# A change to a kernel

A Trainium2 kernel in raw Bass for eight cores. Each change is traced through the code before it is run; then its result is given, and at the end why.

## The inputs

From the reference program:

~~~python
kernel_name = 'mk_xattn_seq_d2_seqx_r4_d8e294'
~~~

The reference program's inputs, by name, type and shape, before any split over the cores:

~~~text
x: float32 [8, 256, 512]
ctx_2048: float32 [8, 256, 512]
L0_xattn_Wq: float32 [32, 256]
L0_xattn_bq: float32 [32]
L0_xattn_Wk: float32 [32, 256]
L0_xattn_bk: float32 [32]
L0_xattn_Wv: float32 [256, 256]
L0_xattn_bv: float32 [256]
L1_xattn_ln1_w: float32 [512]
L1_xattn_ln1_b: float32 [512]
L1_xattn_ln2_w: float32 [512]
L1_xattn_ln2_b: float32 [512]
L1_xattn_maa_x: float32 [512]
L1_xattn_maa_w1: float32 [512, 160]
L1_xattn_maa_w2: float32 [5, 32, 512]
L1_xattn_maa_stack: float32 [1, 5, 512]
L1_xattn_time_decay: float32 [512]
L1_xattn_td_w1: float32 [512, 64]
L1_xattn_td_w2: float32 [64, 512]
L1_xattn_u: float32 [32, 16, 1]
L1_xattn_Wr: float32 [512, 512]
L1_xattn_Wk: float32 [512, 512]
L1_xattn_Wv: float32 [512, 512]
L1_xattn_Wg: float32 [512, 512]
L1_xattn_Wo: float32 [512, 512]
L1_xattn_gn_w: float32 [512]
L1_xattn_gn_b: float32 [512]
L1_xattn_ffn_maa_k: float32 [512]
L1_xattn_ffn_maa_r: float32 [512]
L1_xattn_Wfk: float32 [512, 512]
L1_xattn_Wfr: float32 [512, 512]
L1_xattn_Wfv: float32 [512, 512]
~~~

## The kernel

This version passes the check below. Parts that the changes do not touch are left out, as marked.

~~~python
from contextlib import ExitStack
import concourse.bass as bass
from concourse import mybir
ALU = mybir.AluOpType
ACT = mybir.ActivationFunctionType
AX_X = mybir.AxisListType.X
F32 = mybir.dt.float32
NCORES = 8
P = 128
TOK, E = 256, 512
NH = 2
T = TOK // NH
NT = E // P
DQ = 32
H, D = 32, 16
SL = E // P
G = D // SL
DM, DD = 32, 64
NMIX = 5
# ... lines 20 to 30 stand in the diff
VECS = ["ln1_w", "ln1_b", "maa_x", "time_decay", "u", "gn_w", "gn_b", "ln2_w", "ln2_b", "ffn_k", "ffn_r"]
IDENT0 = 0
BV0 = IDENT0 + P
VEC0 = BV0 + NH
MAA0 = VEC0 + len(VECS) * SL
CONST_W = MAA0 + NMIX * SL
# ... lines 37 to 45 stand in the diff
_INS = ["wqk", "bqk", "ctx", "x", "wv", "consts", "heads", "state", "maa_w1", "maa_w2", "td_w1", "td_w2",
        "Wv", "Wk", "Wr", "Wg", "Wo", "Wfk", "Wfr", "Wfv"]
def xattn_rwkv_kernel(nc, io, out_dram):
    with ExitStack() as ctx:
        def sb(name, *shape):
# ... lines 51 to 57 stand in the diff
        consts = sb("consts", P, CONST_W)
        heads = sb("heads", P, HEADS_W)
        state_in = sb("state_in", P, STATE_W)
        maa_w1 = sb("maa_w1", P, SL, NMIX * DM)
        maa_w2a = sb("maa_w2a", P, SL, P)
# ... lines 63 to 69 left out
        vecs = {n: consts[:, VEC0 + i * SL:VEC0 + (i + 1) * SL] for i, n in enumerate(VECS)}
# ... lines 71 to 76 left out
        wait_col = sb("wait_col", P, 1)
        x_in, ctx_in = sb("x_in", P, NH, E), sb("ctx_in", P, NH, E)
        th_ffn = sb("th_ffn", P, NH, E)
# ... lines 80 to 84 left out
        inv_diag = sb("inv_diag", P, NT, P)
        x_res = sb("x_res", P, NH, E)
        xn = sb("xn", P, NH, E)
        ln_stat, ln_mv, ln_var, ln_rstd = sb("ln_stat", P, NH, 6), sb("ln_mv", P, NH, 2), sb("ln_var", P, NH), sb("ln_rstd", P, NH)
        xa, sx = sb("xa", P, SL, ROW), sb("sx", P, SL, TOK)
        h_a = sb("h_a", P, TOK)
        low_act = sb("low_act", DD + DM, TOK)
# ... lines 92 to 100 stand in the diff
        bonus = exp_T[:, 0:2, :].rearrange("p a (c t) -> p (a c) t", t=TOK)
        bonus_v = exp_T[:, 2:4, :].rearrange("p a (c t) -> p (a c) t", t=TOK)
# ... lines 103 to 110 stand in the diff
        xn2 = xn
        xc, sx2 = xa, sx
        xk2, xr2 = ctx_in[:, :, :].rearrange("p a (c t) -> p (a c) t", t=TOK), x_in[:, :, :].rearrange("p a (c t) -> p (a c) t", t=TOK)
# ... lines 114 to 125 stand in the diff
        def slots(ps):
            return ps[:, :].rearrange("p (s t) -> p s t", t=T)
        def toks(h):
            return slice(h * T, (h + 1) * T)
        w_qk, ctx_landed, w_bqk, w_v0, w_const, w_heads, w_state, w_mix = (sem(n) for n in [
            "w_qk", "ctx_landed", "w_bqk", "w_v0", "w_const", "w_heads", "w_state", "w_mix"])
        x_landed = [sem(f"x{c}_landed") for c in range(NH)]
        w_landed = {n: sem(f"{n}_landed") for n in ["Wv", "Wk", "Wr", "Wg", "Wo", "Wfk", "Wfr", "Wfv"]}
        spread_ready = sem("spread_ready")
        vrep_landed = [sem(f"vrep{gp}_landed") for gp in range(G // GP)]
        out_stored = sem("out_stored")
        consts_set = sem("consts_set")
        q_filled, k_filled, q_ready, k_ready_a, v0_filled, vT_ready = sem("q_filled"), sem("k_filled"), sem("q_ready"), sem("k_ready_a"), sem("v0_filled"), sem("vT_ready")
        scores_filled, max_ready, exp_ready, sum_inv_ready = sem("scores_filled"), sem("max_ready"), sem("exp_ready"), sem("sum_inv_ready")
        attn_ready, attnT_filled = sem("attn_ready"), sem("attnT_filled")
        attnT_ready = [sem(f"attnT{n}_ready") for n in range(NT)]
        attn_filled, x_mid_ready = sem("attn_filled"), sem("x_mid_ready")
# ... lines 143 to 157 stand in the diff
        mean_filled, centred, sq_ready, var_filled, gstd_ready, grstd_ready = (sem(n) for n in [
            "mean_filled", "centred", "sq_ready", "var_filled", "gstd_ready", "grstd_ready"])
        weighted, normed, gated, wo_filled, x1_ready = (sem(n) for n in ["weighted", "normed", "gated", "wo_filled", "x1_ready"])
        gate_b_ready, wfk_x_ready = sem("gate_b_ready"), sem("wfk_x_ready")
        sx2_scaled = sem("sx2_scaled")
        shift_diff_ready, shift_filled, sx2_first_ready = sem("shift_diff_ready"), sem("shift_filled"), sem("sx2_first_ready")
        neg_mean2_ready, mean2_scaled = sem("neg_mean2_ready"), sem("mean2_scaled")
        stat2_ready, mv2_ready, lvar2_ready, lrstd2_ready, xn2_ready = (sem(n) for n in [
            "stat2_ready", "mv2_ready", "lvar2_ready", "lrstd2_ready", "xn2_ready"])
        fk1_filled = sem("fk1_filled")
# ... lines 168 to 181 stand in the diff
            return bank[FRONT_BANKS[h, use]]
        def filled(h, use):
            return AT[h, use] + 1
# ... lines 185 to 190 stand in the diff
        @block.sync
        def _(sp):
            def load(dst, src, s):
                sp.dma_start(dst, src).then_inc(s, 16)
# ... lines 195 to 224 left out
        W_MIX = 16 * 5
        CONSTS_SET = 4
        @block.tensor
        def _(pe):
            mm = nc.tensor.matmul
# ... lines 230 to 237 left out
            def attention_scores():
# ... lines 239 to 250 left out
                for n in range(NT):
                    rows = slice(n * DQ, (n + 1) * DQ)
# ... lines 253 to 276 left out
            def claim(h, use):
                ps = FRONT_BANKS[h, use]
                before = [u for u in FRONT[:AT[h, use]] if FRONT_BANKS[u] == ps]
                if before:
                    pe.wait_ge(*drained(*before[-1]))
                return bank[ps]
            def front_xnT(h):
# ... lines 284 to 287 left out
                last.then_inc(front_filled, 1)
            def front_w1_first():
                pe.wait_ge(w_mix, W_MIX)
# ... lines 291 to 294 left out
                last.then_inc(front_filled, 1)
            def front_w1_gate():
                ps = claim(0, "w1b")
                for s in range(SL):
                    last = mm(ps[DD:DD + DM, 0:T], maa_w1[:, s, P:NMIX * DM], xx[:, s, :], start=(s == 0), stop=(s == SL - 1))
# ... lines 300 to 315 stand in the diff
                if h > 0 or f == MIX_G:
                    pe.wait_ge(hb_ready, h + 1)
                ps = slots(claim(h, f"m{f}"))
                lo = f * DM % P
                w2, hid = (maa_w2a, h_a) if f * DM < P else (maa_w2b, h_b)
                for s in range(SL):
                    last = mm(ps[:, s, :], w2[lo:lo + DM, s, :], hid[lo:lo + DM, toks(h)], start=True, stop=True)
                last.then_inc(front_filled, 1)
            def project(h, use, name, f, outs=range(SL), last_part=True):
# ... lines 325 to 330 left out
                if last_part:
                    last.then_inc(front_filled, 1)
# ... lines 333 to 338 left out
            def td_hidden(h):
# ... lines 340 to 345 left out
                last.then_inc(front_filled, 1)
            def td_out(h):
                pe.wait_ge(tw_ready, h + 1)
# ... lines 349 to 351 left out
                last.then_inc(front_filled, 1)
            def wkv_bonus(h):
                pe.wait_ge(w_heads, 16)
                pe.wait_ge(bonus_ready, h + 1)
                for s in range(SL):
                    last = mm(head_bank[:, 0:T], head_sum, bonus[:, s, toks(h)], start=(s == 0), stop=(s == SL - 1))
# ... lines 358 to 369 stand in the diff
                pe.wait_ge(bonus_v_ready, h + 1)
                mm(reduce_bank[:, :], ident, bonus_v[:, :, toks(h)], start=False, stop=False)
            def head_means(h, src, ready, ps, done):
                for s in range(SL):
                    pe.wait_ge(ready, h * SL + s // PAIR * PAIR + PAIR)
                    last = mm(ps, head_mean, src[:, s, toks(h)], start=(s == 0), stop=(s == SL - 1))
                last.then_inc(done, 1)
            def token_sum(ps, x, w, slots_of, first, last, cols=slice(0, E)):
                for s in slots_of:
                    done = mm(ps[:, cols], x[:, s], w[:, s, cols], start=(first and s == slots_of[0]), stop=(last and s == slots_of[-1]))
# ... lines 380 to 387 stand in the diff
                pe.wait_ge(w_landed["Wo"], 16)
                pe.wait_ge(gate_b_ready, (h + 1) * SL)
                token_sum(wo_bank, gate_b[:, :, toks(h)], w_tok["Wo"], slots_of, False, False, cols)
            def back_wo(h):
# ... lines 392 to 395 left out
            def back_xcT(h):
                pe.wait_ge(xn2_ready, h + 1)
                for s in range(SL):
                    last = nc.tensor.transpose(slots(xcT_bank)[:, s, :], xn2[:, h, s * P:(s + 1) * P], ident)
# ... lines 400 to 406 stand in the diff
            def back_fk(outs):
                pe.wait_ge(w_landed["Wfk"], 16)
                ps = slots(claim(0, "fk"))
                pe.wait_ge(xc_ready, 1 + SL)
                for o in outs:
                    for w, x in ((w_proj["Wfk"], xc[:, :, 1:HROW]), (wfk_x, sx2[:, :, toks(0)])):
                        if o == 0 and w is wfk_x:
                            pe.wait_ge(sx2_ready, SL)
# ... lines 415 to 418 left out
                if outs[-1] == SL - 1:
                    last.then_inc(front_filled, 1)
            def back_fk_by_slot():
                for s in range(SL):
                    pe.wait_ge(xk2_ready, s + 1)
                    for o in range(SL):
                        if s == 0 and o == 0:
                            pe.wait_ge(relu_ready, 1)
                        last = mm(fk_bank[o][:, 0:T], w_proj["Wfk"][:, s, o, :], xk2[:, s, toks(1)], start=(s == 0), stop=(s == SL - 1))
                        if s == SL - 1:
# ... lines 429 to 434 stand in the diff
                pe.wait_ge(w_landed["Wfv"], 16)
                pe.wait_ge(kk_ready, (h + 1) * SL)
# ... lines 437 to 442 stand in the diff
                if slots_of[-1] == SL - 1:
                    last.then_inc(fv_filled, 1)
            pe.wait_ge(consts_set, 1)
# ... lines 446 to 528 left out
        def _(dve):
# ... lines 530 to 558 left out
            def normalise(dst, h, mean, inv_std, done):
                v.tensor_scalar(dst[:, h, :].rearrange("p (s g h) -> p h g s", s=SL, g=G), x_res[:, h, :].rearrange("p (h g s) -> p h g s", s=SL, g=G),
                                mean, inv_std, ALU.subtract, ALU.mult).then_inc(done, 1)
            def front_ln(h):
# ... lines 563 to 567 left out
                v.tensor_scalar(ln_var[:, h:h + 1], ln_mv[:, h, 1:2], EPS, None, ALU.add).then_inc(lvar_ready, 1)
# ... lines 569 to 571 left out
            def front_tokens(h):
                dve.wait_ge(w_const, 16)
                dve.wait_ge(xa_prev_ready, 1)
                for s in range(SL):
                    now = xa[:, s, h * T + 1:(h + 1) * T + 1]
                    dve.wait_ge(xa_ready, s + 1)
# ... lines 578 to 587 stand in the diff
                else:
                    dve.wait_ge(front_filled, filled(h, f"m{f}"))
                    ps = slots(front_bank(h, f"m{f}"))
                    for s in range(SL):
                        last = v.scalar_tensor_tensor(xm[f][:, s, :], ps[:, s, :], maa_stack[:, f, s:s + 1], sx[:, s, toks(h)], ALU.add, ALU.mult)
                    last.then_inc(mixed[f], 1)
                if h > 0 and f == MIX_W:
                    return
                dve.wait_ge(mixed[f], h + 1)
                v.tensor_tensor(xm[f][:, :, :], xm[f][:, :, :], xa[:, :, h * T + 1:(h + 1) * T + 1], ALU.add).then_inc(xm_ready[f], 1)
            def wkv_bonus(h):
                dve.wait_ge(k_ready, KEYS_READY[h])
                dve.wait_ge(ru_ready, (h + 1) * SL)
                v.tensor_tensor(bonus[:, :, toks(h)], bonus[:, :, toks(h)], k_sb[:, :, toks(h)], ALU.mult).then_inc(bonus_ready, 1)
            def wkv_bonus_v(h):
# ... lines 603 to 646 stand in the diff
                m_row = mean_of.unsqueeze(1).to_broadcast([P, PAIR, T])
                for q in range(0, SL, PAIR):
                    v.tensor_tensor(y[:, q:q + PAIR, toks(h)], y[:, q:q + PAIR, toks(h)], m_row, ALU.subtract).then_inc(centred, PAIR)
            def back_weight(h):
                dve.wait_ge(gate_w_ready, (h + 1) * SL)
                dve.wait_ge(centred, (h + 1) * SL)
                v.tensor_tensor(yw[:, :, toks(h)], y[:, :, toks(h)], gate_w[:, :, toks(h)], ALU.mult).then_inc(weighted, 1)
            def back_scale(h):
# ... lines 655 to 659 left out
                for s in range(0, SL, step):
                    r_row = rstd[:, toks(h)].unsqueeze(1).to_broadcast([P, step, T])
                    v.tensor_tensor(yw[:, s:s + step, toks(h)], yw[:, s:s + step, toks(h)], r_row, ALU.mult).then_inc(normed, step)
# ... lines 663 to 673 left out
            def back_keys(h):
                for s in range(SL):
                    now, n = xc[:, s, h * T + 1:(h + 1) * T + 1], h * SL + s + 1
# ... lines 677 to 680 left out
            def back_receptance(h):
                now = xc[:, :, h * T + 1:(h + 1) * T + 1]
                if h == 0:
                    dve.wait_ge(sx2_scaled, SL)
                    v.tensor_tensor(xr2[:, :, toks(h)], xr2[:, :, toks(h)], now, ALU.add).then_inc(xr2_ready, SL)
                    return
                dve.wait_ge(sx2_ready, (h + 1) * SL)
                for s in range(SL):
                    v.scalar_tensor_tensor(xr2[:, s, toks(h)], sx2[:, s, toks(h)], vecs["ffn_r"][:, s:s + 1], now[:, s, :], ALU.mult, ALU.add).then_inc(xr2_ready, 1)
            def back_out(h):
                dve.wait_ge(th_ffn_ready, h + 1)
                for c, cols in enumerate(FV_COLS):
                    n = h * len(FV_COLS) + c + 1
                    dve.wait_ge(fv_filled, n)
                    v.scalar_tensor_tensor(th_ffn[:, h, cols], th_ffn[:, h, cols], 1.0, fv_bank[c][:, 0:cols.stop - cols.start], ALU.add, ALU.mult).then_inc(gated_ffn, 1)
                    dve.wait_ge(gated_ffn, n)
                    v.scalar_tensor_tensor(x_res[:, h, cols], th_ffn[:, h, cols], 0.5, x_res[:, h, cols], ALU.mult, ALU.add).then_inc(out_ready, 1)
# ... lines 698 to 704 stand in the diff
            front_ln(0)
            front_ln_apply(0)
            attention_residual(1)
# ... lines 708 to 712 left out
            front_ln_apply(1)
            mix(0, MIX_R)
            wkv_kv(0, 0)
# ... lines 716 to 768 stand in the diff
            back_scale(1)
            back_ln(1)
            back_ln_apply(1)
# ... lines 772 to 776 left out
        def _(act):
            a = nc.scalar.activation
            def attention_inputs():
                act.wait_ge(consts_set, CONSTS_SET)
                a(wait_col[:, :], half_neg[:, :], ACT.Exp)
                act.wait_ge(w_bqk, 16)
                act.wait_ge(k_filled, 1)
                a(k_rep, k_bank[:, :], ACT.Identity, bias=bqk[:, 1:2]).then_inc(k_ready_a, 1)
# ... lines 785 to 787 left out
            def value_copy(c):
                act.wait_ge(v0_filled, 2 * c + 2)
                a(vT[:, 2 * c:2 * c + 2, :].rearrange("p m c -> p (m c)"), value_bank[c][:, :], ACT.Copy).then_inc(vT_ready, 1)
            def attn_copy(n):
                act.wait_ge(attnT_filled, n + 1)
                a(exp_T[:, n, :], attnT_bank[n][:, :], ACT.Copy).then_inc(attnT_ready[n], 1)
            def front_prev():
                act.wait_ge(w_state, 16)
                a(xa[:, :, 0], prev_att, ACT.Copy).then_inc(xa_prev_ready, 1)
            def front_xa(h):
                act.wait_ge(front_filled, filled(h, "xnT"))
                ps = slots(front_bank(h, "xnT"))
                for s in range(SL):
                    a(xa[:, s, h * T + 1:(h + 1) * T + 1], ps[:, s, :], ACT.Identity, bias=vecs["ln1_b"][:, s:s + 1], scale=vecs["ln1_w"][:, s:s + 1]).then_inc(xa_ready, 1)
            def front_h(h):
                act.wait_ge(front_filled, filled(h, "w1"))
# ... lines 804 to 810 stand in the diff
            def td_hidden(h):
                act.wait_ge(front_filled, filled(h, "td1"))
# ... lines 813 to 827 stand in the diff
            def spread(g):
                act.wait_ge(front_filled, filled(0, f"spread{g}"))
                a(vrep[:, g, :, toks(0)], slots(front_bank(0, f"spread{g}")), ACT.Copy).then_inc(spread_ready, 1)
            def first_keys(use, some):
                act.wait_ge(front_filled, filled(0, use))
                a(k_sb[:, some, toks(0)], slots(front_bank(0, use))[:, some, :], ACT.Copy).then_inc(k_ready, 1)
            def front_gate(h):
                act.wait_ge(front_filled, filled(h, "g"))
                a(gate[:, :, toks(h)], slots(front_bank(h, "g")), ACT.Silu).then_inc(gate_ready, 1)
            def gate_affine(h):
                act.wait_ge(gate_ready, h + 1)
                act.wait_ge(front_filled, filled(1, "w1"))
                for s in range(SL):
                    a(gate_w[:, s, toks(h)], gate[:, s, toks(h)], ACT.Copy, scale=vecs["gn_w"][:, s:s + 1]).then_inc(gate_w_ready, 1)
# ... lines 842 to 844 left out
            def wkv_finish(h):
                act.wait_ge(reduced, (h + 1) * SL)
                for q in range(0, SL, PAIR):
                    a(y[:, q:q + PAIR, toks(h)], slots(reduce_bank)[:, q:q + PAIR, :], ACT.Copy).then_inc(y_ready, PAIR)
            def back_x1(h):
                act.wait_ge(stat2_ready, h + 1)
                a(x_res[:, h, :], wo_bank[:, :], ACT.Copy).then_inc(x1_ready, 1)
# ... lines 852 to 857 left out
            def back_gstd(h):
                act.wait_ge(var_filled, h + 1)
                a(rstd[:, toks(h)], var_of, ACT.Sqrt, bias=eps_col[:, 0:1]).then_inc(gstd_ready, 1)
            def mix_bias(h, f):
                act.wait_ge(front_filled, filled(h, f"m{f}"))
# ... lines 863 to 874 stand in the diff
                for s in range(SL):
                    a(wfk_x[:, s], w_proj["Wfk"][:, s], ACT.Copy, scale=vecs["ffn_k"][:, s:s + 1]).then_inc(wfk_x_ready, 1)
            def back_apply(h):
                act.wait_ge(mv2_ready, h + 1)
                a(ln2_neg_mean[:, :], ln2_mv[:, h, 0:1], ACT.Copy, scale=-1.0).then_inc(neg_mean2_ready, 1)
                act.wait_ge(neg_mean2_ready, 1)
                act.wait_ge(lrstd2_ready, h + 1)
                a(ln2_shift[:, :], ln2_neg_mean[:, :], ACT.Copy, scale=ln2_rstd[:, h:h + 1]).then_inc(mean2_scaled, 1)
                act.wait_ge(mean2_scaled, 1)
                a(xn2[:, h, :].rearrange("p (s g h) -> p h g s", s=SL, g=G), wo_bank[:, :].rearrange("p (h g s) -> p h g s", s=SL, g=G),
                  ACT.Identity, bias=ln2_shift[:, 0:1], scale=ln2_rstd[:, h:h + 1]).then_inc(xn2_ready, 1)
            def back_shift(h):
                act.wait_ge(shift_filled, h + 1)
                for s in range(SL):
                    a(sx2[:, s, h * T + 1:(h + 1) * T], slots(shift_bank)[:, s, 1:T], ACT.Copy, scale=vecs["ln2_w"][:, s:s + 1]).then_inc(sx2_ready, 1)
            def back_scale_shift(h):
                act.wait_ge(sx2_ready, (h + 1) * SL)
                act.wait_ge(sx2_first_ready, 1)
# ... lines 893 to 898 stand in the diff
            def back_xc(h):
                act.wait_ge(xcT_filled, h + 1)
                if h == 0:
                    a(xc[:, :, 0], prev_ffn, ACT.Copy).then_inc(xc_ready, 1)
# ... lines 903 to 905 left out
            def back_kk(h):
                if h == 0:
                    act.wait_ge(front_filled, filled(h, "fk"))
                    a(kk[h], slots(front_bank(h, "fk")), ACT.Relu).then_inc(relu_ready, 1)
                    act.wait_ge(relu_ready, 1)
                    a(kk[h], kk[h], ACT.Square).then_inc(kk_ready, SL)
                    return
                for o in range(SL):
                    act.wait_ge(fk1_filled, o + 1)
                    a(kk[h][:, o, :], fk_bank[o][:, 0:T], ACT.Relu).then_inc(relu_ready, 1)
                    act.wait_ge(relu_ready, 1 + o + 1)
                    a(kk[h][:, o, :], kk[h][:, o, :], ACT.Square).then_inc(kk_ready, 1)
            def back_th(h):
                act.wait_ge(fr_filled, h + 1)
                act.wait_ge(weighted, NH)
                a(th_ffn[:, h, :], fr_bank[h][:, :], ACT.Tanh, scale=0.5).then_inc(th_ffn_ready, 1)
# ... lines 922 to 924 left out
            value_copy(0)
            attention_exp(2)
            attention_exp(3)
# ... lines 928 to 934 stand in the diff
            first_keys("k0", slice(0, 1))
            td_hidden(0)
            spread(0)
# ... lines 938 to 942 left out
            td_rate(0, 1)
            td_decay(0, 1)
            first_keys("k", slice(1, SL))
# ... lines 946 to 954 stand in the diff
            mix_bias(1, MIX_V)
            mix_bias(1, MIX_K)
            td_decay(0, 3)
# ... lines 958 to 964 left out
            evacuate(1, "k", k_sb, k_ready)
            for s in range(SL):
                td_rate(1, s)
# ... lines 968 to 976 stand in the diff
            td_decay(1, 2)
            td_decay(1, 3)
            back_x1(0)
# ... lines 980 to 996 left out
        def _(pool):
            g_ = nc.gpsimd
            def ln_power(h, var, rstd_col, lvar_s, lrstd_s):
                pool.wait_ge(lvar_s, h + 1)
                g_.tensor_tensor(rstd_col[:, h:h + 1], var[:, h:h + 1], half_neg[:, 0:1], ALU.pow).then_inc(lrstd_s, 1)
            def row0(h, c):
                s, gp = divmod(c, G // GP)
                freed = h * NCH + c - NS
                if freed >= 0:
                    pool.wait_ge(reduced, freed // (G // GP) + 1)
                if h > 0:
# ... lines 1008 to 1016 stand in the diff
                g_.tensor_scalar(exp_n[:, n, :], exp_n[:, n, :], sum_inv[:, n:n + 1], 1.0, ALU.mult, ALU.mult).then_inc(attn_ready, 1)
            for h in range(NH):
                ln_power(h, ln_var, ln_rstd, lvar_ready, lrstd_ready)
            pool.wait_ge(w_const, 16)
# ... lines 1021 to 1037 stand in the diff
    import concourse.bacc as bacc
    from concourse import mybir as _mybir
    from concourse.bass_utils import run_bass_kernel_spmd as run
    def t(name):
# ... lines 1042 to 1073 left out
    for core in range(NCORES):
        c = context[core]
        states = c[2:2 + D].reshape(H, G, SL * D).swapaxes(0, 1).reshape(P, SL * D)
# ... lines 1077 to 1084 left out
~~~

## The check

Each version is built for the chip and then run in the instruction-level simulator with its race detector on. The run must end, and the outputs must be finite and agree with the reference within bounds. A version can fail by a data race, a semaphore race, a deadlock, NaN or inf, wrong values, a read of memory that it has not written, or a refusal by the build. The simulator fills memory that was never written with NaN and refuses most reads of bytes that still belong to an earlier tile.

## Change 1, to the kernel above

~~~diff
--- before.py
+++ after.py
@@ -20,11 +20,14 @@
 MIX_K, MIX_W, MIX_V, MIX_R, MIX_G = range(NMIX)
 ROW = TOK + 1
 HROW = T + 1
+NO_DECAY = 200.0
+DVE_KV = 2
+SROWS = 4
 PAIR = 2
 GP = 2
 CROWS = GP * SL
 NCH = SL * G // GP
-NS = 6
+NS = 8
 EPS = 1e-5
 LAST_COLS = 160
 FILL = 256
@@ -37,9 +40,9 @@
 HEADS_W = H + 2 * P
 STATE_W = SL * D + 2 * SL
 FRONT_BANKS = {(0, "xnT"): 0, (0, "w1"): 1, (0, "m2"): 2, (0, "m0"): 0, (0, "m1"): 6, (0, "m3"): 5, (0, "v"): 1, (0, "k0"): 3, (0, "td1"): 0,
-               (0, "spread0"): 4, (0, "spread1"): 6, (0, "td2"): 1, (0, "spread2"): 2, (0, "spread3"): 4, (0, "k"): 0, (1, "xnT"): 3,
-               (0, "w1b"): 5, (0, "r"): 6, (0, "m4"): 5, (1, "w1"): 2, (1, "m2"): 0, (1, "m0"): 6, (0, "g"): 1, (1, "m1"): 2, (1, "v"): 0, (1, "m3"): 6,
-               (1, "td1"): 2, (1, "k"): 0, (1, "td2"): 6, (1, "r"): 0, (1, "m4"): 2, (1, "g"): 1, (0, "fk"): 0}
+               (0, "spread0"): 4, (0, "spread1"): 6, (0, "td2"): 3, (0, "spread2"): 2, (0, "spread3"): 4, (0, "k"): 0, (1, "xnT"): 2,
+               (0, "w1b"): 6, (0, "r"): 7, (0, "m4"): 0, (1, "w1"): 2, (1, "m2"): 6, (1, "m0"): 0, (0, "g"): 2, (1, "m1"): 6, (1, "v"): 0, (1, "m3"): 2,
+               (1, "td1"): 6, (1, "k"): 0, (1, "td2"): 6, (1, "r"): 2, (1, "m4"): 0, (1, "g"): 0, (0, "fk"): 0}
 FRONT = list(FRONT_BANKS)
 AT = {use: i for i, use in enumerate(FRONT)}
 FILLS = {"load": 4, "ln": 1, "shift": 2, "h": 1}
@@ -51,7 +54,7 @@
             return ctx.enter_context(nc.sbuf_tensor(name, list(shape), F32))
         def sem(name):
             return ctx.enter_context(nc.semaphore(name))
-        states = sb("states", P, NS, CROWS, HROW)
+        states = sb("states", P, NS, CROWS, T)
         wqk = states[:, 0:1, :, :].rearrange("p b r t -> p (b r t)")[:, 0:NH * 2 * P].rearrange("p (c d) -> p c d", d=2 * P)
         bqk = sb("bqk", P, 2)
         wv = sb("wv", P, NH, TOK)
@@ -92,9 +95,10 @@
         tw, h_b = low_act[0:DD], low_act[DD:DD + DM]
         xm = [sb(f"xm{f}", P, SL, T) for f in range(NMIX)]
         xx = xm[MIX_G]
-        rate = inv_diag
-        k_sb, v_sb, r_sb, gate = (sb(n, P, SL, TOK) for n in ["k_sb", "v_sb", "r_sb", "gate"])
-        decay = sb("decay", P, SL, CROWS, HROW)
+        rate = sb("rate", P, NH, SL, HROW)
+        k_sb, v_sb, gate = (sb(n, P, SL, TOK) for n in ["k_sb", "v_sb", "gate"])
+        xx1 = sb("xx1", P, SL, T)
+        last_decay, last_kv = sb("last_decay", P, SL), sb("last_kv", P, SL, D)
         vrep = sb("vrep", P, G, SL, TOK)
         exp_n = vrep[:, 0:2, :, :].rearrange("p g s t -> p (g s t)").rearrange("p (n m) -> p n m", m=E)
         carry = sb("carry", P, NCH, CROWS)
@@ -103,8 +107,6 @@
         y = xn[:, :, :].rearrange("p a (c t) -> p (a c) t", t=TOK)
         sq, rstd = vT, wv[:, 0, :]
         gate_w, gate_b, yw = th_ffn[:, :, :].rearrange("p a (c t) -> p (a c) t", t=TOK), bonus, bonus_v
-        th_flat = th_ffn[:, :, :].rearrange("p a n -> p (a n)")
-        maa_w1x = [th_flat[:, s * NMIX * DM:(s + 1) * NMIX * DM] for s in range(SL - 1)] + [ctx_in[:, 0, 0:NMIX * DM]]
         wfk_x = w_proj["Wv"]
         ln2_stat, ln2_mv, ln2_var, ln2_rstd = sb("ln2_stat", P, NH, 6), sb("ln2_mv", P, NH, 2), sb("ln2_var", P, NH), sb("ln2_rstd", P, NH)
         ln2_neg_mean, ln2_shift = sb("ln2_neg_mean", P, 1), sb("ln2_shift", P, 1)
@@ -114,12 +116,12 @@
         shift_diff = xk2[:, 2, 0:T]
         kk = [inv_diag[:, :, :], exp_sum[:, :].rearrange("p (s t) -> p s t", t=T)]
         bank = [ctx.enter_context(nc.psum_tensor(f"bank{i}", [P, 512], F32)) for i in range(8)]
-        reduce_bank, head_bank, wo_bank, xcT_bank, fill_bank = bank[3], bank[4], bank[5], bank[6], bank[7]
-        w1_bank = reduce_bank
+        reduce_bank, head_bank, wo_bank, xcT_bank, fill_bank = bank[3], bank[4], bank[7], bank[6], bank[7]
+        decay_bank = (bank[1], bank[5])
         mean_of, var_of = head_bank[:, T:2 * T], xcT_bank[:, 0:T]
-        fr_bank, fv_bank = (bank[2], xcT_bank), (bank[7], bank[2])
-        fk_bank = (bank[0], bank[1], bank[3], bank[4])
-        shift_bank = bank[2]
+        fr_bank, fv_bank = (bank[0], xcT_bank), (bank[5], bank[1])
+        fk_bank = (bank[2], bank[7], bank[3], bank[4])
+        shift_bank = wo_bank
         FV_COLS = (slice(0, E - LAST_COLS), slice(E - LAST_COLS, E))
         q_bank, k_bank, out_bank, value_bank = bank[0], bank[1], (bank[4], bank[5]), (bank[6], bank[7])
         score_bank, attnT_bank = bank[2:6], bank[0:4]
@@ -143,15 +145,16 @@
         front_filled = sem("front_filled")
         stat_ready, mv_ready, lvar_ready, lrstd_ready, xn_ready = (sem(n) for n in ["stat_ready", "mv_ready", "lvar_ready", "lrstd_ready", "xn_ready"])
         xa_prev_ready = sem("xa_prev_ready")
-        xa_ready, sx_ready, w1x_ready = sem("xa_ready"), sem("sx_ready"), sem("w1x_ready")
+        xa_ready, sx_ready, sx1_ready, sx1_scaled, xx1_ready = (sem(n) for n in ["xa_ready", "sx_ready", "sx1_ready", "sx1_scaled", "xx1_ready"])
         xx_ready, ha_ready, hb_ready = sem("xx_ready"), sem("ha_ready"), sem("hb_ready")
         mixed = [sem(f"mixed{f}") for f in range(NMIX)]
         ru_ready = sem("ru_ready")
         mix_biased = [sem(f"mix{f}_biased") for f in range(NMIX)]
         xm_ready = [sem(f"xm{f}_ready") for f in range(NMIX)]
-        tw_ready, rate_ready, decay_ready = sem("tw_ready"), sem("rate_ready"), sem("decay_ready")
-        k_ready, v_ready, r_ready = sem("k_ready"), sem("v_ready"), sem("r_ready")
+        tw_ready, rate_ready, decay_ready, last_decay_ready = sem("tw_ready"), sem("rate_ready"), sem("decay_ready"), sem("last_decay_ready")
+        k_ready, v_ready = sem("k_ready"), sem("v_ready")
         gate_ready, gate_w_ready = sem("gate_ready"), sem("gate_w_ready")
+        pool_kv_ready, last_kv_ready = sem("pool_kv_ready"), sem("last_kv_ready")
         kv_ready, row0_ready, scanned, carried, prod_ready, reduced = (sem(n) for n in [
             "kv_ready", "row0_ready", "scanned", "carried", "prod_ready", "reduced"])
         bonus_ready, bonus_filled, bonus_v_ready, y_ready = sem("bonus_ready"), sem("bonus_filled"), sem("bonus_v_ready"), sem("y_ready")
@@ -168,14 +171,20 @@
         xcT_filled, xc_ready, sx2_ready, xk2_ready, xr2_ready = (sem(n) for n in ["xcT_filled", "xc_ready", "sx2_ready", "xk2_ready", "xr2_ready"])
         relu_ready, kk_ready, fr_filled, th_ffn_ready, fv_filled, gated_ffn, out_ready = (sem(n) for n in [
             "relu_ready", "kk_ready", "fr_filled", "th_ffn_ready", "fv_filled", "gated_ffn", "out_ready"])
-        DRAINED = {"xnT": (xa_ready, SL), "w1": (ha_ready, 1), "w1b": (hb_ready, 1), "v": (v_ready, 1), "k0": (k_ready, 1), "r": (ru_ready, SL),
+        DRAINED = {"xnT": (xa_ready, SL), "w1": (ha_ready, 1), "w1_1": (hb_ready, 2), "w1b": (hb_ready, 1), "v": (v_ready, 1), "k0": (k_ready, 1), "r": (ru_ready, SL),
                    "td1": (tw_ready, 1), "td2": (rate_ready, SL), "g": (gate_ready, 1), "fk": (relu_ready, 1)}
         DRAINED.update({f"m{f}": (mixed[f], 1) for f in range(NMIX)})
         DRAINED.update({f"spread{g}": (spread_ready, g + 1) for g in range(G)})
         KEYS_READY = (2, 3)
+        MIXES = [f"m{f}" for f in range(NMIX)]
         def drained(h, use):
             if use == "k":
                 return k_ready, KEYS_READY[h]
+            if use == "w1" and h > 0:
+                return DRAINED["w1_1"]
+            if use in MIXES and biased(h, MIXES.index(use)):
+                f = MIXES.index(use)
+                return mix_biased[f], (h + 1 - FIRST_BIASED[f]) * SL
             s, per = DRAINED[use]
             return s, (h + 1) * per
         def front_bank(h, use):
@@ -185,6 +194,12 @@
         def buf(h, c):
             return (h * NCH + c) % NS
         FIRST_BIASED = [1, 1, 1, 1, 0]
+        def kv_operands(h, c):
+            s, gp = divmod(c, G // GP)
+            now = slice(h * T, (h + 1) * T - 1)
+            v_rows = vrep[:, gp * GP:(gp + 1) * GP, :, now].rearrange("p g s t -> p (g s) t")
+            k_row = k_sb[:, s, now].unsqueeze(1).to_broadcast([P, CROWS, T - 1])
+            return states[:, buf(h, c), :, 1:T], v_rows, k_row
         def biased(h, f):
             return h >= FIRST_BIASED[f]
         block = ctx.enter_context(nc.Block())
@@ -300,16 +315,12 @@
                 last.then_inc(front_filled, 1)
             def front_w1(h):
                 pe.wait_ge(w_mix, W_MIX)
-                wide = claim(h, "w1")
-                parts = ((wide[:, 0:T], 0, P), (w1_bank[DD:DD + DM, 0:T], P, NMIX * DM))
-                pe.wait_ge(w1x_ready, SL)
-                for s in range(SL):
-                    pe.wait_ge(xa_ready, NH * SL)
-                    for ps, lo, hi in parts:
-                        mm(ps, maa_w1[:, s, lo:hi], xa[:, s, h * T + 1:(h + 1) * T + 1], start=(s == 0), stop=False)
-                    pe.wait_ge(sx_ready, h * SL + s + 1)
-                    for ps, lo, hi in parts:
-                        last = mm(ps, maa_w1x[s][:, lo:hi], sx[:, s, toks(h)], start=False, stop=(s == SL - 1))
+                ps = claim(h, "w1")
+                pe.wait_ge(xx1_ready, 1)
+                for s in range(SL):
+                    mm(ps[:, 0:T], maa_w1[:, s, 0:P], xx1[:, s, :], start=(s == 0), stop=(s == SL - 1))
+                for s in range(SL):
+                    last = mm(ps[DD:DD + DM, T:2 * T], maa_w1[:, s, P:NMIX * DM], xx1[:, s, :], start=(s == 0), stop=(s == SL - 1))
                 last.then_inc(front_filled, 1)
             def mix(h, f):
                 pe.wait_ge(ha_ready, h + 1)
@@ -358,12 +369,15 @@
                 last.then_inc(bonus_filled, 1)
             def wkv_reduce(h, s):
                 pe.wait_ge(w_heads, 16)
-                if s == 0 and h > 0:
-                    pe.wait_ge(y_ready, h * SL)
+                if s == 0:
+                    if h > 0:
+                        pe.wait_ge(y_ready, h * SL)
+                    else:
+                        pe.wait_ge(rate_ready, SL)
                 for g in range(G):
                     if g % GP == 0:
                         pe.wait_ge(prod_ready, h * NCH + (s * G + g) // GP + 1)
-                    rows = states[:, buf(h, s * G // GP + g // GP), (g % GP) * SL:(g % GP + 1) * SL, 0:T]
+                    rows = states[:, buf(h, s * G // GP + g // GP), (g % GP) * SL:(g % GP + 1) * SL, :]
                     last = mm(reduce_bank[H * g:H * (g + 1), :], red, rows, start=(s == 0), stop=(s == SL - 1))
                 last.then_inc(reduced, 1)
             def wkv_bonus_out(h):
@@ -380,8 +394,7 @@
                 return done
             def back_residual(h):
                 if h > 0:
-                    pe.wait_ge(xn2_ready, h)
-                pe.wait_ge(gate_ready, 1)
+                    pe.wait_ge(sx2_ready, h * SL)
                 pe.wait_ge(x_mid_ready, h + 1)
                 mm(wo_bank[:, :], ident, x_res[:, h, :], start=True, stop=False)
             def back_bias(h, slots_of, cols=slice(0, E)):
@@ -400,7 +413,7 @@
                 last.then_inc(xcT_filled, 1)
             def back_shift(h):
                 pe.wait_ge(shift_diff_ready, 1)
-                pe.wait_ge(mixed[MIX_G], NH)
+                pe.wait_ge(xn2_ready, h + 1)
                 for s in range(SL):
                     last = mm(slots(shift_bank)[:, s, 1:T], xn2[:, h, s * P:(s + 1) * P], shift_diff[:, 1:T], start=True, stop=True)
                 last.then_inc(shift_filled, 1)
@@ -429,6 +442,8 @@
                             last.then_inc(fk1_filled, 1)
             def back_fr(h):
                 pe.wait_ge(w_landed["Wfr"], 16)
+                if h == 0:
+                    pe.wait_ge(relu_ready, 1)
                 pe.wait_ge(xr2_ready, (h + 1) * SL)
                 token_sum(fr_bank[h], xr2[:, :, toks(h)], w_tok["Wfr"], range(SL), True, True).then_inc(fr_filled, 1)
             def back_fv(h, c, slots_of=range(SL)):
@@ -437,6 +452,8 @@
                 pe.wait_ge(th_ffn_ready, 1)
                 if h > 0:
                     pe.wait_ge(gated_ffn, (h - 1) * len(FV_COLS) + c + 1)
+                else:
+                    pe.wait_ge(scanned, NH * NCH * GP)
                 cols = FV_COLS[c]
                 for s in slots_of:
                     last = mm(fv_bank[c][:, 0:cols.stop - cols.start], kk[h][:, s], w_tok["Wfv"][:, s, cols], start=(s == 0), stop=(s == SL - 1))
@@ -578,10 +595,9 @@
                     v.tensor_tensor(sx[:, s, toks(h)], xa[:, s, h * T:(h + 1) * T], now, ALU.subtract).then_inc(sx_ready, 1)
                     dve.wait_ge(sx_ready, s + 1)
                     v.scalar_tensor_tensor(xx[:, s, :], sx[:, s, toks(h)], vecs["maa_x"][:, s:s + 1], now, ALU.mult, ALU.add).then_inc(xx_ready, 1)
-            def front_shift(h):
-                dve.wait_ge(xa_ready, (h + 1) * SL)
-                v.tensor_tensor(sx[:, :, toks(h)], xa[:, :, h * T:(h + 1) * T], xa[:, :, h * T + 1:(h + 1) * T + 1], ALU.subtract).then_inc(sx_ready, SL)
             def mix(h, f):
+                if h > 0:
+                    dve.wait_ge(sx1_ready, 1)
                 if biased(h, f):
                     dve.wait_ge(mix_biased[f], (h + 1 - FIRST_BIASED[f]) * SL)
                     v.tensor_tensor(xm[f][:, :, :], xm[f][:, :, :], sx[:, :, toks(h)], ALU.mult).then_inc(mixed[f], 1)
@@ -603,44 +619,38 @@
                 dve.wait_ge(bonus_filled, h + 1)
                 c_row = head_bank[:, 0:T].unsqueeze(1).to_broadcast([P, SL, T])
                 v.tensor_tensor(bonus_v[:, :, toks(h)], v_sb[:, :, toks(h)], c_row, ALU.mult).then_inc(bonus_v_ready, 1)
-            def wkv_kv(h, c, n=1):
+            def wkv_kv(h, c):
                 s, gp = divmod(c, G // GP)
-                if c == 0:
-                    dve.wait_ge(k_ready, 1 if h == 0 else KEYS_READY[h])
-                if h == 0 and s == 1:
-                    dve.wait_ge(k_ready, KEYS_READY[h])
-                if c < G // GP:
-                    if h == 0:
-                        dve.wait_ge(spread_ready, GP * (gp + n))
-                    else:
-                        for landed in vrep_landed[gp:gp + n]:
-                            dve.wait_ge(landed, 16 * GP * G)
-                freed = h * NCH + c + n - 1 - NS
-                if freed >= 0:
-                    dve.wait_ge(reduced, freed // (G // GP) + 1)
-                    if freed < NCH:
-                        dve.wait_ge(carried, freed + 1)
-                v_rows = vrep[:, gp * GP:(gp + n) * GP, :, toks(h)].rearrange("p g s t -> p (g s) t")
-                k_row = k_sb[:, s, toks(h)].unsqueeze(1).to_broadcast([P, n * CROWS, T])
-                st = states[:, buf(h, c):buf(h, c) + n, :, 1:HROW].rearrange("p b r t -> p (b r) t")
-                v.tensor_tensor(st, v_rows, k_row, ALU.mult).then_inc(kv_ready, n)
+                dve.wait_ge(k_ready, 1)
+                dve.wait_ge(spread_ready, GP * (gp + 1))
+                v.tensor_tensor(*kv_operands(h, c), ALU.mult).then_inc(kv_ready, 1)
             def wkv_scan(h, c):
-                s = c // (G // GP)
-                dve.wait_ge(kv_ready, h * NCH + c + 1)
+                n = h * SL + c // (G // GP)
                 dve.wait_ge(row0_ready, h * NCH + c + 1)
-                w, st = decay[:, s, :, :].rearrange("p a t -> p (a t)"), states[:, buf(h, c), :, :].rearrange("p a t -> p (a t)")
-                pieces = GP if h == 0 and c == 0 else 1
-                for g in range(pieces):
-                    dve.wait_ge(decay_ready, (h * SL + s) * GP + (g + 1) * GP // pieces)
-                    cols = slice(g * CROWS * HROW // pieces, (g + 1) * CROWS * HROW // pieces)
-                    v.tensor_tensor_scan(st[:, cols], w[:, cols], st[:, cols], 0.0, ALU.mult, ALU.add).then_inc(scanned, GP // pieces)
+                if h * NCH + c < DVE_KV:
+                    dve.wait_ge(kv_ready, c + 1)
+                else:
+                    dve.wait_ge(pool_kv_ready, h * NCH + c + 1 - DVE_KV)
+                dve.wait_ge(decay_ready, n + 1)
+                for lo in range(0, CROWS, SROWS):
+                    st = states[:, buf(h, c), lo:lo + SROWS, :].rearrange("p a t -> p (a t)")
+                    v.tensor_tensor_scan(st, decay_bank[n % 2][:, :], st, 0.0, ALU.mult, ALU.add).then_inc(scanned, 1)
+            def wkv_carry(c):
+                s, gp = divmod(c, G // GP)
+                dve.wait_ge(scanned, GP * (c + 1))
+                dve.wait_ge(last_decay_ready, 1)
+                dve.wait_ge(last_kv_ready, 1)
+                v.scalar_tensor_tensor(carry[:, c, :], states[:, buf(0, c), :, T - 1], last_decay[:, s:s + 1],
+                                       last_kv[:, s, gp * CROWS:(gp + 1) * CROWS], ALU.mult, ALU.add).then_inc(carried, 1)
             def wkv_prod(h, c, n=1):
                 s = c // (G // GP)
                 if c == 0:
-                    dve.wait_ge(r_ready, h + 1)
+                    dve.wait_ge(front_filled, filled(h, "r"))
                 dve.wait_ge(scanned, GP * (h * NCH + c + n))
-                r_row = r_sb[:, s, toks(h)].unsqueeze(1).to_broadcast([P, n * CROWS, T])
-                st = states[:, buf(h, c):buf(h, c) + n, :, 0:T].rearrange("p b r t -> p (b r) t")
+                if h == 0:
+                    dve.wait_ge(carried, c + n)
+                r_row = slots(front_bank(h, "r"))[:, s, :].unsqueeze(1).to_broadcast([P, n * CROWS, T])
+                st = states[:, buf(h, c):buf(h, c) + n, :, :].rearrange("p b r t -> p (b r) t")
                 v.tensor_tensor(st, st, r_row, ALU.mult).then_inc(prod_ready, n)
             def back_centre(h):
                 dve.wait_ge(mean_filled, h + 1)
@@ -698,7 +708,7 @@
             v.memset(ones[:, :], 1.0).then_inc(consts_set, 1)
             v.memset(eps_col[:, :], EPS).then_inc(consts_set, 1)
             v.memset(half_neg[:, :], -0.5).then_inc(consts_set, 1)
-            v.memset(decay[:, :, :, 0:1], 0.0).then_inc(consts_set, 1)
+            v.memset(rate[:, :, :, 0:1], NO_DECAY).then_inc(consts_set, 1)
             dve.wait_ge(consts_set, CONSTS_SET)
             attention()
             attention_residual(0)
@@ -716,53 +726,51 @@
             wkv_scan(0, 0)
             wkv_kv(0, 1)
             wkv_scan(0, 1)
-            wkv_kv(0, 2, 2)
-            front_shift(1)
             wkv_scan(0, 2)
+            wkv_carry(0)
+            wkv_carry(1)
+            wkv_prod(0, 0, 2)
             wkv_scan(0, 3)
             wkv_bonus(0)
-            wkv_prod(0, 0, 2)
             mix(0, MIX_G)
-            wkv_kv(0, 4, 2)
+            wkv_carry(2)
+            wkv_carry(3)
+            wkv_prod(0, 2, 2)
             mix(1, MIX_V)
-            wkv_prod(0, 2, 2)
+            wkv_scan(0, 4)
             mix(1, MIX_K)
             wkv_bonus_v(0)
+            wkv_scan(0, 5)
             mix(1, MIX_W)
-            wkv_scan(0, 4)
-            wkv_scan(0, 5)
-            wkv_kv(0, 6, 2)
+            wkv_carry(4)
+            wkv_carry(5)
+            wkv_prod(0, 4, 2)
             mix(1, MIX_R)
-            wkv_prod(0, 4, 2)
             wkv_scan(0, 6)
             wkv_scan(0, 7)
-            wkv_kv(1, 0)
+            wkv_carry(6)
+            wkv_carry(7)
             wkv_prod(0, 6, 2)
-            wkv_kv(1, 1)
             wkv_scan(1, 0)
             wkv_scan(1, 1)
             back_centre(0)
-            wkv_kv(1, 2)
             back_weight(0)
             wkv_bonus(1)
             back_scale(0)
             wkv_prod(1, 0, 2)
-            wkv_kv(1, 3)
             mix(1, MIX_G)
+            wkv_scan(1, 2)
             back_ln(0)
-            wkv_scan(1, 2)
             wkv_scan(1, 3)
-            wkv_kv(1, 4, 2)
             wkv_prod(1, 2, 2)
             wkv_scan(1, 4)
             wkv_scan(1, 5)
             wkv_bonus_v(1)
             back_receptance(0)
-            wkv_kv(1, 6, 2)
             wkv_prod(1, 4, 2)
             wkv_scan(1, 6)
+            wkv_prod(1, 6)
             wkv_scan(1, 7)
-            wkv_prod(1, 6)
             wkv_prod(1, 7)
             back_centre(1)
             back_weight(1)
@@ -804,7 +812,7 @@
                 ps = front_bank(h, "w1")
                 a(h_a[:, toks(h)], ps[:, 0:T], ACT.Tanh).then_inc(ha_ready, 1)
                 if h > 0:
-                    a(h_b[:, toks(h)], w1_bank[DD:DD + DM, 0:T], ACT.Tanh).then_inc(hb_ready, 1)
+                    a(h_b[:, toks(h)], ps[DD:DD + DM, T:2 * T], ACT.Tanh).then_inc(hb_ready, 1)
             def front_h_gate():
                 act.wait_ge(front_filled, filled(0, "w1b"))
                 a(h_b[:, toks(0)], front_bank(0, "w1b")[DD:DD + DM, 0:T], ACT.Tanh).then_inc(hb_ready, 1)
@@ -813,15 +821,22 @@
                 a(tw[:, toks(h)], front_bank(h, "td1")[0:DD, 0:T], ACT.Tanh).then_inc(tw_ready, 1)
             def td_rate(h, s):
                 act.wait_ge(front_filled, filled(h, "td2"))
-                if h > 0:
-                    act.wait_ge(decay_ready, h * SL * GP)
-                a(rate[:, s, :], slots(front_bank(h, "td2"))[:, s, :], ACT.Exp, bias=vecs["time_decay"][:, s:s + 1]).then_inc(rate_ready, 1)
+                a(rate[:, h, s, 1:HROW], slots(front_bank(h, "td2"))[:, s, :], ACT.Exp, bias=vecs["time_decay"][:, s:s + 1]).then_inc(rate_ready, 1)
             def td_decay(h, s):
-                act.wait_ge(rate_ready, h * SL + s + 1)
-                if h > 0:
-                    act.wait_ge(scanned, (s + 1) * (G // GP) * GP)
-                for g in range(GP):
-                    a(decay[:, s, g * SL:(g + 1) * SL, 1:HROW], rate[:, s, :].unsqueeze(1).to_broadcast([P, SL, T]), ACT.Exp, scale=-1.0).then_inc(decay_ready, 1)
+                n = h * SL + s
+                act.wait_ge(rate_ready, n + 1)
+                if n == 1:
+                    act.wait_ge(mixed[MIX_R], 1)
+                if n >= 2:
+                    act.wait_ge(scanned, (n - 1) * (G // GP) * GP)
+                a(slots(decay_bank[n % 2]), rate[:, h, s, 0:T].unsqueeze(1).to_broadcast([P, SROWS, T]), ACT.Exp, scale=-1.0).then_inc(decay_ready, 1)
+            def td_last():
+                act.wait_ge(rate_ready, SL)
+                a(last_decay[:, :], rate[:, 0, :, T], ACT.Exp, scale=-1.0).then_inc(last_decay_ready, 1)
+            def shift_scale():
+                act.wait_ge(sx1_ready, 1)
+                for s in range(SL):
+                    a(xx1[:, s, :], sx[:, s, toks(1)], ACT.Copy, scale=vecs["maa_x"][:, s:s + 1]).then_inc(sx1_scaled, 1)
             def evacuate(h, use, dst, ready):
                 act.wait_ge(front_filled, filled(h, use))
                 a(dst[:, :, toks(h)], slots(front_bank(h, use)), ACT.Copy).then_inc(ready, 1)
@@ -863,12 +878,6 @@
                 ps = slots(front_bank(h, f"m{f}"))
                 for s in range(SL):
                     a(xm[f][:, s, :], ps[:, s, :], ACT.Identity, bias=maa_stack[:, f, s:s + 1]).then_inc(mix_biased[f], 1)
-            def mix_weights():
-                act.wait_ge(w_mix, W_MIX)
-                act.wait_ge(scores_filled, NT)
-                act.wait_ge(v0_filled, NT)
-                for s in range(SL):
-                    a(maa_w1x[s], maa_w1[:, s, :], ACT.Copy, scale=vecs["maa_x"][:, s:s + 1]).then_inc(w1x_ready, 1)
             def ffn_weights():
                 act.wait_ge(w_landed["Wfk"], 16)
                 act.wait_ge(front_filled, filled(1, "v"))
@@ -893,6 +902,7 @@
                 for s in range(SL):
                     a(xr2[:, s, toks(h)], sx2[:, s, toks(h)], ACT.Copy, scale=vecs["ffn_r"][:, s:s + 1]).then_inc(sx2_scaled, 1)
             def bonus_weight(h):
+                act.wait_ge(front_filled, filled(h, "r"))
                 ps = slots(front_bank(h, "r"))
                 for s in range(SL):
                     a(bonus[:, s, toks(h)], ps[:, s, :], ACT.Copy, scale=vecs["u"][:, s:s + 1]).then_inc(ru_ready, 1)
@@ -928,7 +938,6 @@
             value_copy(1)
             attn_copy(2)
             front_prev()
-            mix_weights()
             front_xa(0)
             front_h(0)
             evacuate(0, "v", v_sb, v_ready)
@@ -946,9 +955,10 @@
             front_xa(1)
             td_rate(0, 2)
             td_rate(0, 3)
+            td_last()
             td_decay(0, 2)
             front_h_gate()
-            evacuate(0, "r", r_sb, r_ready)
+            shift_scale()
             bonus_weight(0)
             mix_bias(0, MIX_G)
             front_h(1)
@@ -968,9 +978,8 @@
             td_decay(1, 0)
             td_decay(1, 1)
             bring_sqrt()
-            evacuate(1, "r", r_sb, r_ready)
+            bonus_weight(1)
             wkv_finish(0)
-            bonus_weight(1)
             back_square(0)
             back_gstd(0)
             mix_bias(1, MIX_G)
@@ -1008,9 +1017,29 @@
                     pool.wait_ge(carried, c + 1)
                 first = carry[:, c, :] if h > 0 else state0[:, s * D + gp * CROWS:s * D + (gp + 1) * CROWS]
                 g_.tensor_copy(states[:, buf(h, c), :, 0], first).then_inc(row0_ready, 1)
-            def keep_last(c):
-                pool.wait_ge(scanned, GP * (c + 1))
-                g_.tensor_copy(carry[:, c, :], states[:, buf(0, c), :, T]).then_inc(carried, 1)
+            def products(h, c):
+                s, gp = divmod(c, G // GP)
+                pool.wait_ge(k_ready, KEYS_READY[h])
+                if h == 0:
+                    pool.wait_ge(spread_ready, GP * (gp + 1))
+                else:
+                    pool.wait_ge(vrep_landed[gp], 16 * GP * G)
+                freed = h * NCH + c - NS
+                if freed >= 0:
+                    pool.wait_ge(reduced, freed // (G // GP) + 1)
+                g_.tensor_tensor(*kv_operands(h, c), ALU.mult).then_inc(pool_kv_ready, 1)
+            def last_products():
+                pool.wait_ge(k_ready, KEYS_READY[0])
+                pool.wait_ge(spread_ready, G)
+                v_last = vrep[:, :, :, T - 1].rearrange("p g s -> p (g s)").unsqueeze(1).to_broadcast([P, SL, D])
+                k_last = k_sb[:, :, T - 1].unsqueeze(2).to_broadcast([P, SL, D])
+                g_.tensor_tensor(last_kv[:, :, :], v_last, k_last, ALU.mult).then_inc(last_kv_ready, 1)
+            def front_shift():
+                pool.wait_ge(xa_ready, NH * SL)
+                g_.tensor_tensor(sx[:, :, toks(1)], xa[:, :, T:2 * T], xa[:, :, T + 1:2 * T + 1], ALU.subtract).then_inc(sx1_ready, 1)
+            def front_input():
+                pool.wait_ge(sx1_scaled, SL)
+                g_.tensor_tensor(xx1[:, :, :], xx1[:, :, :], xa[:, :, T + 1:2 * T + 1], ALU.add).then_inc(xx1_ready, 1)
             pool.wait_ge(consts_set, CONSTS_SET)
             for n in range(NT):
                 pool.wait_ge(sum_inv_ready, n + 1)
@@ -1021,17 +1050,27 @@
             pool.wait_ge(v0_filled, NT)
             g_.tensor_tensor(shift_diff[:, 1:T], ident[:, 0:T - 1], ident[:, 1:T], ALU.subtract).then_inc(shift_diff_ready, 1)
             pool.wait_ge(w_state, 16)
-            for c in range(NS):
+            for c in range(NCH):
                 row0(0, c)
-            for c in range(NCH):
-                keep_last(c)
-                if c + NS < NH * NCH:
-                    row0(*divmod(c + NS, NCH))
+            products(0, 2)
+            front_shift()
+            last_products()
+            products(0, 3)
+            front_input()
+            for c in range(4, NCH):
+                products(0, c)
+            for c in range(4):
+                row0(1, c)
+                products(1, c)
             ln_power(0, ln2_var, ln2_rstd, lvar2_ready, lrstd2_ready)
+            for c in range(4, 6):
+                row0(1, c)
+                products(1, c)
             pool.wait_ge(xc_ready, 1 + SL)
             g_.tensor_tensor(sx2[:, :, 0], xc[:, :, 0], xc[:, :, 1], ALU.subtract).then_inc(sx2_first_ready, 1)
-            for c in range(NCH + NS, NH * NCH):
-                row0(*divmod(c, NCH))
+            for c in range(6, NCH):
+                row0(1, c)
+                products(1, c)
             ln_power(1, ln2_var, ln2_rstd, lvar2_ready, lrstd2_ready)
 def kernel(**inputs):
     import numpy as np
~~~

### Trace

1. Hunks in order.
- Constants: NS 6→8; adds NO_DECAY, DVE_KV=2, SROWS=4.
- FRONT_BANKS: new banks, same key order. `states` rows shrink from 129 to 128.
- Buffers: `rate` becomes its own [P,2,4,129]. `decay` and `r_sb` go; `xx1`, `last_decay` and `last_kv` arrive.
- PSUM: decay in banks 1/5, wo and shift in 7, fr 0/6, fv 5/1, fk 2/7/3/4.
- Semaphores: sx1_ready, sx1_scaled, xx1_ready, last_decay_ready, pool_kv_ready, last_kv_ready; r_ready goes. `drained` gains cases; `kv_operands` is new.
- PE: front_w1 in one bank; new waits in wkv_reduce, back_residual, back_shift, back_fr, back_fv.
- DVE: kv for two chunks only, scan from PSUM, wkv_carry, prod reading r from PSUM, new order.
- ACT: td_rate/td_decay/td_last, shift_scale, bonus_weight waits, no mix_weights.
- Pool: products, last_products, front_shift, front_input, new order.

2. Is there space? `states` is 8·8·128·4 = 32768 B against 24768 B. Removed: decay 16512 B and r_sb 4096 B. Added: rate 4128 B, xx1 2048 B, and under 300 B of small columns. The total falls. `wqk` needs 512 elements and slot 0 has 1024. This closes.

3. Is the scan aligned? Column 0 holds row0 with rate 200, and exp(-200) is 0 in fp32, so each row restarts. Column t uses rate[t], the decay of token t-1, and kv of token t-1 (`states[..., 1:T]`, 127 tokens). The carry is `states[..., T-1]` times exp(-rate[T]) plus the product at T-1; `last_kv` is indexed by (g s), which matches gp·8. The memset of `rate` stays the fourth printed consts_set increment, and ACT waits for 4. Values agree.

4. Do the scan counts agree? Each chunk makes 8/4 = 2 scans, so scanned rises by GP=2. td_decay n=2 waits (2-1)·2·2 = 4, all of n=0 in bank 1. n=7 waits 24, which is n=5 finished in bank 5. n=1 waits mixed[MIX_R] ≥ 1, covering m3 in bank 5. For n=0, bank 1 held v, which ACT evacuated ahead of td_rate(0,0), and td_decay waits rate_ready ≥ 1 from that later ACT instruction. back_fv waits 32 = 16 chunks·2. All close.

5. Do Pool and DVE agree on products? scan(0,2) waits pool_kv_ready 1, scan(0,7) waits 6, scan(1,0) waits 7 and scan(1,7) waits 14. Pool makes 6 for half 0 and 8 for half 1. products(1,0) has freed=0 and waits reduced 1; products(1,7) waits reduced 4. Half 1 also waits k_ready 3 and vrep_landed 128. Reuse is covered, because reduced implies the product, and the half 0 product waits carried.

6. Can the chain lock? carry(0) needs td_last and last_products. td_last precedes td_decay(0,2) on ACT, so it does not wait for scans. last_products needs front_shift, hence xa_ready 8 from front_xa(1), also before td_decay(0,2). td_decay(0,2) waits scanned 4, from scans (0,0) and (0,1), whose inputs come from DVE products and early row0. front_input needs shift_scale, which follows those. No cycle appears in the printed lines.

7. Bank claims. w1b takes bank 6 after spread1 (spread_ready 2). m4(0) in 0 follows k (k_ready 2); m0(1) in 0 waits mix_biased[4] ≥ 4. w1(1) in 2 follows xnT(1); g(0) in 2 waits hb_ready 2. td2(1) in 6 waits tw_ready 2. r(1) in 2 waits mix_biased[3] ≥ 4. m4(1) in 0 waits k_ready 3, g(1) waits mix_biased[4] ≥ 8, and fk waits gate_ready 2. In front_w1 the second group's start clears bits in bank 2, but the first group is complete and its data stays, as the Trainium skill's PSUM page states. td2(0) in bank 3 is covered by rate_ready 4 before the first reduce.

8. Who now reads r(0) in bank 7? ACT: `a(bonus[:, s, toks(h)], ps[:, s, :], ACT.Copy, scale=...)`, four reads with ru_ready increments. DVE: `r_row = slots(front_bank(h, "r"))[:, s, :]` in wkv_prod. Previously r_sb kept DVE out of that bank. Are the two engines ordered? The Trainium skill's PSUM page says that two engines on one bank × quadrant collide, ScalarE read against VectorE read included, and that readers can get wrong data.

9. Waits before prod(0,0,2) on DVE: front_filled ≥ filled(0,"r"), scanned ≥ 4, carried ≥ 2. The carries add last_decay_ready (td_last, before bonus_weight on ACT) and last_kv_ready (Pool, k_ready and spread_ready). None includes ru_ready. ru_ready is waited only in wkv_bonus(0), and the new order is prod(0,0,2), scan(0,3), bonus(0); the old order put bonus(0) before prod.

10. Could ACT be ordered from its side? bonus_weight(0) waits front_filled only. Before it stand td_decay(0,2), with scanned ≥ 4, front_h_gate and shift_scale, with sx1_ready ≥ 1. None waits prod_ready. Pool issues front_shift and then last_products, so shift_scale and the four copies run around the time DVE does scan(0,2), two carries and the product. Both touch all 128 partitions of bank 7, with nothing between them.

11. Is half 1 the same? bonus_weight(1) reads bank 2; DVE does wkv_bonus(1), with ru_ready ≥ 8, before prod(1,0,2). That half is ordered. back_x1 likewise waits stat2_ready before ACT reads wo_bank, so ACT and DVE reads of one bank are kept apart there.

12. Other reuse of bank 7: back_residual(0) no longer waits gate_ready, and its place relative to the last reduce is left out. fk_bank[1] and shift_bank also share bank 7; the ACT order of shift and xc is left out. Neither decides the verdict.

13. Arithmetic, counts and claims hold. The fault met first is the unordered ACT and DVE access to bank 7 by bonus_weight(0) and wkv_prod(0,0,2). The remaining doubt is whether the check reports a pair of reads. The forecast is a PSUM bank conflict.

Verdict before the run: it fails with a data race (chance of passing: 27 in 100).

### Result

The version failed with a data race.

~~~text
PsumBankConflict: PSUM bank conflict (core 0): DVE READ(bank7) and the earlier Activation READ(bank7) both use PSUM bank 7, partitions 0-31, and nothing orders them: the earlier instruction is Activation instruction #44 and engine DVE is only synchronized with Activation instructions through #34.
Prior Instruction I-1213 : ACT Activation out=[dt.float32@exp_T_set+768:[[2048, 128], [1, 128]]] in=[dt.float32@bank7_set+384:[[512, 128], [1, 128]], 0, dt.float32@consts_set+149:[[194, 128], [1, 1]], 0] func=ActivationFunctionType.Copy  update:S[ru_ready]++1
Current Instruction I-905 : DVE TensorTensor out=[dt.float32@states_set:[[8192, 128], [1, 2048]]] in=[dt.float32@states_set:[[8192, 128], [1, 2048]], dt.float32@bank7_set:[[512, 128], [0, 16], [1, 128]]] op=AluOpType.mult  update:S[prod_ready]+=2
~~~

## Trying a fix

Steps 8 to 10 found it: Activation #44 is bonus_weight(0)'s read at bank7+384, the last slot; I-905 is wkv_prod(0,0,2), synchronized only through #34. The product must wait for ru_ready, SL per half. wkv_bonus(1) already does so before half 1's products.

~~~diff
--- before.py
+++ after.py
@@ -647,4 +647,5 @@
                 if c == 0:
                     dve.wait_ge(front_filled, filled(h, "r"))
+                    dve.wait_ge(ru_ready, (h + 1) * SL)
                 dve.wait_ge(scanned, GP * (h * NCH + c + n))
                 if h == 0:
~~~

Count 4 arrives with the fourth copy, so every ACT read of bank 7 precedes the products; count 8 adds nothing new in half 1. The copies wait on scans (0,0) and (0,1), Pool's front_shift and PE's fill, none of which needs prod_ready in printed lines, so no cycle is expected. The remaining risk is a hidden fault in the reuse of bank 7 by wo_bank or fill_bank, whose PE order is left out. Chance of passing: 82 in 100.

The patched version passed the check.

The run confirms that the added wait orders bank 7's receptance reads; the patched version was not run on a chip. It cures the fault and gives up the overlap of the first product with the copies. Restoring `wkv_bonus(0)` before that product would also supply the order. The forecast's "every ACT read of bank 7" is too wide: `back_x1` and `back_apply` read `wo_bank`, also bank 7, later. Its caution about PE's order rested on left-out lines.

## Why change 1 failed

The rule that decides the case is that two engines may not use one PSUM bank and quadrant with nothing ordering them, reads against reads included; the check applies it and the Trainium skill's PSUM page states it. Before the change DVE multiplied by the SBUF copy `r_sb` and ACT alone read the bank. A chip would be harmed whenever the reads overlap: that page measures `PSUM_COLLISION` and wrong data for the pair.

The trace in hindsight. The forecast was right, and by the real cause. Steps 8 to 10 decided it. Step 11 correctly clears half 1, where `wkv_bonus(1)` comes before the products. Step 10's "around the time" is a timing guess, not needed, since the check asks only for an order. Step 12 rested on left-out lines about bank 7; it named no fault, and the patched version, which leaves those lines alone, shows none to the simulator. The result settles step 13's doubt: a pair of reads is reported.

To carry over. When a change drops an SBUF copy and lets a second engine read the PSUM bank directly, list every engine that still reads or writes that bank and find the wait, or chain of waits, that orders each pair of engines on a shared quadrant, reads against reads included; moving a call that held such a wait counts too.
